# A change to a kernel

A Trainium2 kernel in raw Bass. Each change is traced through the code before it is run; then its result is given, and at the end why.

## The inputs

From the reference program:

~~~python
kernel_name = 'mk_recurrent_d1_jaxref_r8_3ca12a'
~~~

The reference program's inputs, by name, type and shape:

~~~text
L0_attn_x: float32 [8, 512, 128]
L0_attn_ln1_w: float32 [128]
L0_attn_ln1_b: float32 [128]
L0_attn_in_proj_w: float32 [644, 128]
L0_attn_conv_w: float32 [384, 4]
L0_attn_conv_b: float32 [384]
L0_attn_dt_bias: float32 [4]
L0_attn_A_log: float32 [4]
L0_attn_D: float32 [4]
L0_attn_norm_w: float32 [256]
L0_attn_out_proj_w: float32 [128, 256]
L0_attn_ln2_w: float32 [128]
L0_attn_ln2_b: float32 [128]
L0_attn_mlp_w1: float32 [512, 128]
L0_attn_mlp_b1: float32 [512]
L0_attn_mlp_w2: float32 [128, 512]
L0_attn_mlp_b2: float32 [128]
L0_ffn_n1_w: float32 [128]
L0_ffn_n2_w: float32 [128]
L0_ffn_wq: float32 [128, 128]
L0_ffn_wk: float32 [128, 128]
L0_ffn_wv: float32 [128, 128]
L0_ffn_wo: float32 [128, 128]
L0_ffn_qn_w: float32 [8]
L0_ffn_kn_w: float32 [8]
L0_ffn_gate_w: float32 [4, 128]
L0_ffn_e0_up: float32 [256, 128]
L0_ffn_e0_down: float32 [128, 256]
L0_ffn_e1_w1: float32 [256, 128]
L0_ffn_e1_w2: float32 [256, 128]
L0_ffn_e1_down: float32 [128, 256]
L0_ffn_e2_l1: float32 [256, 128]
L0_ffn_e2_l2: float32 [256, 256]
L0_ffn_e2_l3: float32 [256, 256]
L0_ffn_e2_l4: float32 [128, 256]
L0_ffn_e3_down: float32 [128, 128]
L0_ffn_e3_up: float32 [256, 128]
L0_ffn_e3_out: float32 [128, 256]
~~~

## The kernel

This version passes the check below. Parts that the changes do not touch are left out, as marked.

~~~python
from contextlib import ExitStack
import concourse.bass as bass
from concourse import mybir
F32 = mybir.dt.float32
F32R = mybir.dt.float32r
BF16 = mybir.dt.bfloat16
ALU = mybir.AluOpType
ACT = mybir.ActivationFunctionType
AX = mybir.AxisListType
P = 128
B, L, D = 8, 512, 128
T = L // P
NH, HP, NS = 4, 64, 64
DI = NH * HP
CONV = DI + 2 * NS
TAPS = 4
AH, HD = 16, 8
G = 4
E = 4
MASKED = 32
OC = D - MASKED
EPS = 1e-5
EPS_RMS = 1.1920929e-07
FMAX = 3.4028234663852886e38
NEG = -1e30
EXP_LN = "natural_log_exp_and_others"
UNIT = ((0, 512),), ((0, 512),), ((0, 384),), ((0, 384),), ((0, 256), (256, 128)), ((0, 256), (256, 128))
UNITS = len(UNIT)
MAX_AT = {e: 3 * UNITS + e for e in range(UNITS)}
LAST_MAX = max(MAX_AT)
TAP_AT = {0: (0, 2), 2: (0, 1), 4: (0, 0), 6: (1, 2), 8: (1, 1), 10: (1, 0)}
WEIGHTS_FROM = 5
DT_STEPS = 19
SIGMOID_AT = {5: (0, 1, 2), 11: (3, 4)}
JOIN_AT = {13: (0, 1), 15: (2,)}
XN_AT = {3: (0, 1), 4: (2, 3)}
STATS_AT = 9
NORM_AT = (11, 13, 17)
W_COLS = {}
_at = 0
for _name, _n in (("qkv", 3 * D), ("x", CONV), ("zdt", DI + NH), ("wo", OC), ("op", 2 * D),
                  ("gate", E), ("e0u", 256), ("e3a", 128), ("e2a", 256), ("w1", 512),
                  ("e3b", 256), ("e2b", 512), ("e2c", 512), ("e1a", 256), ("e1b", 256),
# ... lines 44 to 46 left out
W_TOTAL = _at
W_HEAD = W_COLS["zdt"][1]
V_LN1W, V_LN1B, V_N1W, V_LN2W, V_LN2B, V_N2W = range(6)
V_B1, V_NORM, V_CONVB, V_CONVW, V_DCH = 6, 10, 12, 15, 27
V_TOTAL = 29
R_DTB, R_ALOG, R_QN, R_KN, R_B2 = 0, 4, 8, 16, 24
R_TOTAL = 24 + D
def build(nc, x, weights, vectors, rows, consts, out):
    with ExitStack() as ctx:
        def sb(name, shape, dt=F32):
            return ctx.enter_context(nc.sbuf_tensor("sb_" + name, shape, dt))
        def ps(name, shape, dt=F32):
            return ctx.enter_context(nc.psum_tensor(name, shape, dt))
        per, lead, made = {}, {}, []
        def signal(name, per_round, ahead=0):
            sem = ctx.enter_context(nc.semaphore(name))
            per[sem.name], lead[sem.name] = per_round, ahead
            made.append(sem)
            return sem
        def at(sem, r, k):
            return (r + 2 + lead[sem.name]) * per[sem.name] + k
        W = sb("W", [P, W_TOTAL])
        vec = sb("vec", [P, V_TOTAL])
        row = sb("row", [P, R_TOTAL])
        cst = sb("cst", [P, 5 * P + 16])
        ident = cst[:, 0:P]
        upto = cst[:, P:2 * P]
        after = cst[:, 2 * P:3 * P]
        ones = cst[:, 3 * P:4 * P]
        future = cst[:, 4 * P:5 * P]
        before = cst[:, 5 * P:5 * P + 16].rearrange("p (e f) -> p e f", e=E)
        identb = sb("identb", [P, P], BF16)
        maskb = sb("maskb", [P, P], BF16)
        minus_half = sb("minus_half", [P, 8])
        eps = sb("eps", [P, 2])
        wqk = sb("wqk", [P, AH, HD])
        neg_a = sb("neg_a", [P, NH])
        diag_d = sb("diag_d", [P, 2, P])
        def w(name):
            a, b = W_COLS[name]
            return W[:, a:b]
        def w2(name, n):
            return w(name).rearrange("p (h n) -> p h n", n=n)
        xin = sb("xin", [P, T, D])
        xres = sb("xres", [P, T, D])
        xn = sb("xn", [P, T, D])
        xa = sb("xa", [P, T, D])
        xaT = sb("xaT", [P, L])
        xbT = sb("xbT", [P, L])
        st6 = sb("st6", [P, T, 6])
        mv = sb("mv", [P, T, 2])
        lnv = sb("lnv", [P, 8, T])
        ratio = sb("ratio", [P, T])
        qk = sb("qk", [P, T, 2, AH, HD])
# ... lines 101 to 116 left out
        cm = sb("cm", [P, L])
        xact = sb("xact", [P, 3, L])
        cT = sb("cT", [P, L])
        zraw = sb("zraw", [P, T, DI + NH])
        zs = zraw[:, :, 0:DI]
        sp = sb("sp", [P, 10, T, NH])
        dt = sb("dt", [P, T, NH])
        dta = sb("dta", [P, T, NH])
        dec = sb("dec", [P, 3, T, NH])
        es = sb("es", [P, 2, NH, P])
        cs = sb("cs", [P, T, 32])
# ... lines 128 to 135 left out
        wm = sb("wm", [P, 2, NH, P])
        xdt = sb("xdt", [P, 2, DI])
        xw = sb("xw", [P, 2, DI])
        btok = sb("btok", [P, 2, NS])
        hst = sb("hst", [P, DI])
        hdec = sb("hdec", [NS, DI])
        yc = sb("yc", [P, 2, DI])
        yz = sb("yz", [P, 2, DI])
        junk = sb("junk", [P, 2, DI])
        yss = sb("yss", [P, T])
        ry = sb("ry", [P, 3, T])
# ... lines 147 to 171 left out
        S_all = ps("S", [P, 4, L])
        S = [S_all[:, 2 * i:2 * i + 2, :] for i in range(2)]
        R = [ps(f"R{i}", [P, L]) for i in range(4)]
        def bank(i):
            return S_all[:, i, :]
        c_loaded = signal("c_loaded", 0)
        wh_loaded = signal("wh_loaded", 0)
        wt_loaded = signal("wt_loaded", 0)
        op_scaled = signal("op_scaled", 0)
        x_loaded = signal("x_loaded", 16, 1)
        xres_loaded = signal("xres_loaded", 16)
        c_moved = signal("c_moved", 16)
        m_moved = [signal(f"m_moved{g}", 4 * 16) for g in range(G)]
        out_stored = signal("out_stored", 16)
        last_silu = signal("last_silu", 0)
        last_join = signal("last_join", 0)
        last_stored = signal("last_stored", 0)
        pool_set = signal("pool_set", 0)
        dve_set = signal("dve_set", 0)
        act_set = signal("act_set", 0)
        pool_passed = signal("pool_passed", 0)
        dve_passed = signal("dve_passed", 0)
        sp_passed = signal("sp_passed", 0)
        made.clear()
        qkv_ps = signal("qkv_ps", T)
        xbc_ps = signal("xbc_ps", 3)
        z_ps = signal("z_ps", T)
        op_ps = signal("op_ps", 1)
        ot_ps = signal("ot_ps", G - 1)
        ot3_ps = signal("ot3_ps", 1)
        aoT_ps = signal("aoT_ps", 1)
        wo_ps = signal("wo_ps", 1)
        xfT_ps = signal("xfT_ps", 1)
        x1T_ps = signal("x1T_ps", 1)
        gate_ps = signal("gate_ps", 1)
        up_ps = signal("up_ps", 19)
        qkT_ps = signal("qkT_ps", 2 * G)
        s_ps = signal("s_ps", G * UNITS)
        mT_ps = signal("mT_ps", G // 2)
        e_ps = signal("e_ps", G * UNITS)
        pv_ps = signal("pv_ps", G * UNITS)
        cum_ps = signal("cum_ps", 1)
        csT_ps = signal("csT_ps", 1)
        seg_ps = signal("seg_ps", T)
        xt_ps = signal("xt_ps", T)
        y_ps = signal("y_ps", T)
        hn_ps = signal("hn_ps", T - 1)
        yT_ps = signal("yT_ps", T)
        mlp_ps = signal("mlp_ps", 1)
        moe_ps = signal("moe_ps", T)
        xaT_ps = signal("xaT_ps", 1, 1)
        pe_sems = made[:]
        made.clear()
        ry_sb = signal("ry_sb", 2)
        r2_sb = signal("r2_sb", 2)
        r3_sb = signal("r3_sb", 2)
        qkv_sb = signal("qkv_sb", T)
        sq_sb = signal("sq_sb", 1)
        xc_sb = signal("xc_sb", 3)
# ... lines 231 to 261 left out
        x2_sb = signal("x2_sb", 2)
        nqk_sb = signal("nqk_sb", 3)
        lo_sb = signal("lo_sb", 1)
        xf_sb = signal("xf_sb", 1)
        x1n_sb = signal("x1n_sb", 1)
        gate_sb = signal("gate_sb", 6)
        wts_sb = signal("wts_sb", 13)
        rec_sb = signal("rec_sb", 2)
        kT_sb = signal("kT_sb", G)
        conv_dve = signal("conv_dve", 2 * (TAPS - 1))
        mx_sb = signal("mx_sb", G * UNITS)
        mhl_sb = signal("mhl_sb", 2 * G)
        h1_sb = signal("h1_sb", 2)
        sv_sb = signal("sv_sb", 1)
        cs_sb = signal("cs_sb", 2)
        moe_sb = signal("moe_sb", T * E)
        gr_sb = signal("gr_sb", 1 + T)
        og_sb = signal("og_sb", 3)
        xn_sb = signal("xn_sb", 1)
        xdt_sb = signal("xdt_sb", T)
        gm_sb = signal("gm_sb", T)
        wm_sb = signal("wm_sb", T)
        yc_sb = signal("yc_sb", 2 * (T - 1))
        yz_sb = signal("yz_sb", T)
        h_sb = signal("h_sb", 1 + 2 * (T - 2))
        stat_sb = signal("stat_sb", 2, 1)
        xab_sb = signal("xab_sb", 1, 1)
        dve_sems = made[:]
        made.clear()
        x1b_sb = signal("x1b_sb", 1)
        qw_sb = signal("qw_sb", 1)
        conv_pool = signal("conv_pool", 2 * TAPS - 1)
        spa_sb = signal("spa_sb", 3)
        segr_sb = signal("segr_sb", 1)
        pm_sb = signal("pm_sb", G * UNITS)
        xw_sb = signal("xw_sb", T - 1)
        rn_sb = signal("rn_sb", 10, 1)
        dt_sb = signal("dt_sb", DT_STEPS)
        pool_sems = made[:]
        block = ctx.enter_context(nc.Block())
        def pair_of_exp(e):
            return e % 2 if e > LAST_MAX else 1
        def cols_of(u):
            return UNIT[u][-1][0] + UNIT[u][-1][1]
        def heads_of(u):
            return (0, 1) if u % 2 == 0 else (2, 3)
        @block.sync
        def _(sp_e):
# ... lines 310 to 319 left out
            def move_maxima(g):
                for j in range(4):
                    sp_e.dma_start(qT[32 * j + 24:32 * j + 26, g, :].bitcast(F32),
                                   mT[8 * (g % 2) + 2 * j:8 * (g % 2) + 2 * j + 2, g // 2, :].bitcast(F32))\
                        .then_inc(m_moved[g], 16)
            def rnd(r, tail, head, nxt):
# ... lines 326 to 329 left out
                if head:
                    sp_e.wait_ge(mT_sb, at(mT_sb, r, 1))
                    move_maxima(0)
                    move_maxima(1)
                    sp_e.wait_ge(y_ps, at(y_ps, r, 0))
                    sp_e.sem_inc(sp_passed, 1)
                    sp_e.wait_ge(conv_sb, at(conv_sb, r, 1))
                    sp_e.dma_start(cT[0:NS, :], xact[NS:2 * NS, 2, :]).then_inc(c_moved, 16)
                    sp_e.wait_ge(xn_sb, at(xn_sb, r, 1))
                    sp_e.sem_inc(sp_passed, 1)
# ... lines 340 to 344 left out
                    move_maxima(3)
                if tail and head:
                    sp_e.wait_ge(og_sb, at(og_sb, r, 3))
                    sp_e.dma_start(out[r].rearrange("(t p) c -> p t c", p=P), xres[:])\
                        .then_inc(out_stored, 16)
            rnd(-1, False, True, 1)
            with sp_e.Fori(0, B - 2) as r:
                rnd(r, True, True, r + 2)
            rnd(B - 2, True, True, B - 1)
            rnd(B - 1, True, False, None)
# ... lines 355 to 360 left out
        def _(pe):
            def mm(o, lhsT, rhs, start=True, stop=True):
                return pe.matmul(o, lhsT, rhs, start=start, stop=stop, skip_group_check=True)
            def transposes(o, src):
                for t in range(T):
                    i = pe.transpose(o[:, t * P:(t + 1) * P], src(t), ident)
                return i
            def prep_a(r):
                pe.wait_ge(xab_sb, at(xab_sb, r, 1))
                pe.wait_ge(seg_sb, at(seg_sb, r, T))
                transposes(R[1], lambda t: xa[:, t, :]).then_inc(xaT_ps, 1)
# ... lines 372 to 388 left out
            def max_scores(r, m):
                g, u = m // UNITS, m % UNITS
                if m == 3 * UNITS:
                    pe.wait_ge(dec_sb, at(dec_sb, r, 1))
                else:
                    pe.wait_ge(mx_sb, at(mx_sb, r, m))
                for at_col, n in UNIT[u]:
                    i = n // P - 1
                    for b in range(2):
                        j = 32 * heads_of(u + 1)[b]
                        mm(S[0][:, b, at_col:at_col + n], qT[j:j + 32, g, i * P:(i + 1) * P],
                           kT[j:j + 32, g, 0:n], at_col == 0, False)
            def mask_scores(r, m):
                u = m % UNITS
                first, ends = UNIT[u][0][1] - P, cols_of(u)
                for b in range(2):
                    o = mm(S[0][:, b, first:ends].rearrange("p (i n) -> p i n", n=P), identb[:],
                           maskb[:].unsqueeze(1).broadcast_to([P, (ends - first) // P, P]), False, True)
                o.then_inc(s_ps, 1)
            def turn_maxima(r, pair, o):
                pe.wait_ge(mhl_sb, at(mhl_sb, r, 4 * pair + 4))
                if pair:
                    pe.wait_ge(yz_sb, at(yz_sb, r, 1))
                for t in range(T):
                    i = pe.transpose(o[0:16, t * P:(t + 1) * P],
                                     mhl[:, t, 2 * pair:2 * pair + 2].rearrange("p g j x -> p (g j x)"), ident)
                i.then_inc(mT_ps, 1)
# ... lines 416 to 429 left out
            def exp_scores_of_four(r, e):
                g, u = e // UNITS, e % UNITS
                pe.wait_ge(p_sb, at(p_sb, r, e))
                if e == LAST_MAX + 1:
                    pe.wait_ge(mx_sb, at(mx_sb, r, G * UNITS))
                if u == 0:
                    pe.wait_ge(m_moved[g], at(m_moved[g], r, 64))
                for at_col, n in UNIT[u]:
                    for j in range(4):
                        o = mm(bank(j)[:, at_col:at_col + n], kT[32 * j:32 * j + 32, g, L - n:L - n + P],
                               qT[32 * j:32 * j + 32, g, L - n:L])
                o.then_inc(e_ps, 2)
            def weigh_values(r, e):
# ... lines 443 to 450 left out
                for at_col, n in UNIT[u]:
                    i = T - n // P
                    for j in range(4):
                        o = mm(R[0][32 * j:32 * j + 32, i * P:L], va[:, i, 4 * g + j, :],
                               pr[:, (e + j // 2) % 4, j % 2, at_col:at_col + n], i == 0, i == T - 1)
                o.then_inc(pv_ps, 2)
            def turn_values(r, g):
                pe.wait_ge(oT_sb, at(oT_sb, r, g + 1))
                pe.wait_ge(yz_sb, at(yz_sb, r, g + 1))
                if g == 0:
                    pe.wait_ge(mT_sb, at(mT_sb, r, 2))
                for t in range(T):
                    i = pe.transpose(R[3][:, t * P:(t + 1) * P], oT[:, g % 2, t * P:(t + 1) * P], ident)
                i.then_inc(ot_ps, 1)
            def cumulate(r):
                pe.wait_ge(dt_sb, at(dt_sb, r, DT_STEPS))
                pe.wait_ge(mx_sb, at(mx_sb, r, 3 * UNITS))
                flat = dta[:].rearrange("p c h -> p (c h)")
                for n, lhs in enumerate((upto, after, ones)):
                    i = mm(S[0][:, 0, 16 * n:16 * n + 16], lhs, flat)
                i.then_inc(cum_ps, 1)
            def turn_sums(r):
                pe.wait_ge(cs_sb, at(cs_sb, r, 2))
                pe.wait_ge(act_up, at(act_up, r, 17))
                pe.transpose(R[1][:, 0:P], cs[:].rearrange("p c k -> p (c k)"), ident).then_inc(csT_ps, 1)
            def segments(r, c):
# ... lines 477 to 486 left out
                else:
                    pe.wait_ge(h_sb, at(h_sb, r, 2 * c - 1))
                mm(R[1][:, :], seg_l[:, c, :], seg_r[:].rearrange("p h t -> p (h t)")).then_inc(seg_ps, 1)
            def scan_inputs(r, c):
                s = slice(c * P, (c + 1) * P)
                pe.wait_ge(conv_sb, at(conv_sb, r, 1))
                pe.wait_ge(c_moved, at(c_moved, r, 16))
                if c == 0:
                    pe.wait_ge(moe_sb, at(moe_sb, r, E))
                else:
                    pe.wait_ge(yT_sb, at(yT_sb, r, c))
                for n in range(3):
                    pe.transpose(R[2][:, n * P:(n + 1) * P], xact[:, n, s], ident)
                mm(R[2][:, 3 * P:4 * P], xact[:, 2, s], cT[:, s]).then_inc(xt_ps, 1)
            def scan_outputs(r, c):
                s = slice(c * P, (c + 1) * P)
                pe.wait_ge(xdt_sb, at(xdt_sb, r, c + 1))
                if c == 0:
                    pe.wait_ge(moe_sb, at(moe_sb, r, 2 * E))
                else:
                    pe.wait_ge(h_sb, at(h_sb, r, 2 * c - 1))
                    pe.wait_ge(ao_sb, at(ao_sb, r, 2 * c))
                    mm(R[3][:, DI:2 * DI], cT[:, s], hst[:], True, False)
                for n in range(2):
                    mm(R[3][:, n * P:(n + 1) * P], xact[:, n, s], diag_d[:, n, :], c == 0 and n == 0, False)
                pe.wait_ge(wm_sb, at(wm_sb, r, c + 1))
                for h in range(NH):
                    i = mm(R[3][:, h * HP:(h + 1) * HP], wm[:, c % 2, h, :],
                           xdt[:, c % 2, h * HP:(h + 1) * HP], False, True)
                i.then_inc(y_ps, 1)
            def new_state(r, c):
                pe.wait_ge(xw_sb, at(xw_sb, r, c + 1))
                pe.wait_ge(gm_sb, at(gm_sb, r, c + 1))
                pe.wait_ge(seg_sb, at(seg_sb, r, c + 1))
                mm(R[1][0:NS, 0:DI], btok[:, c % 2, :], xw[:, c % 2, :]).then_inc(hn_ps, 1)
            def turn_y(r, c):
                pe.wait_ge(yz_sb, at(yz_sb, r, c + 1))
                pe.wait_ge(gm_sb, at(gm_sb, r, c + 1))
                for n in range(2):
                    i = pe.transpose(R[2][:, n * P:(n + 1) * P], yz[:, c % 2, n * P:(n + 1) * P], ident)
                i.then_inc(yT_ps, 1)
            def ring_free(r, k):
                if k == 0:
                    pe.wait_ge(xfT_sb, at(xfT_sb, r, 1))
# ... lines 531 to 548 left out
            def up(r, k, name, n, src, ins=None):
                ring_free(r, k)
                if ins is not None:
                    pe.wait_ge(act_up, at(act_up, r, ins))
                if len(src) == 1:
                    lhs = [w(name)[:, n * P:(n + 1) * P]]
                else:
                    lhs = [w2(name, 256)[:, kk, n * P:(n + 1) * P] for kk in range(2)]
                for kk, (a, b) in enumerate(zip(lhs, src)):
                    i = mm(R[k % 4][:, :], a, b, kk == 0, kk == len(src) - 1)
                i.then_inc(up_ps, 1)
            def experts_down(r, t, head):
                ring_free(r, 22 + t)
                if t == 0:
                    pe.wait_ge(act_up, at(act_up, r, 17))
                    pe.wait_ge(h1_sb, at(h1_sb, r, 2))
                if t == 3 and head:
                    pe.wait_ge(segl_sb, at(segl_sb, r, 1 + T))
                for e, (h, name) in enumerate(((h0, "e0d"), (h1, "e1d"), (h2c, "e2d"), (h3b, "e3d"))):
                    for n in range(2):
                        i = mm(R[(22 + t) % 4][:, e * OC:(e + 1) * OC], h[:, n, t * P:(t + 1) * P],
                               w2(name, OC)[:, n, :], n == 0, n == 1)
                i.then_inc(moe_ps, 1)
            def project_x(r, n):
                pe.wait_ge(qkv_sb, at(qkv_sb, r, n + 1))
                mm(bank(n), w("x")[:, n * P:(n + 1) * P], xaT[:]).then_inc(xbc_ps, 1)
            def project_z(r, n):
                t = (3, 0, 1, 2)[n]
                if n == 0:
                    pe.wait_ge(qkv_sb, at(qkv_sb, r, T))
                else:
                    pe.wait_ge(xc_sb, at(xc_sb, r, n))
                mm(bank(t)[:, 0:DI + NH], xaT[:, t * P:(t + 1) * P], w("zdt")).then_inc(z_ps, 1)
            def project_qkv(r, t):
                mm(bank(t)[:, 0:3 * D], xbT[:, t * P:(t + 1) * P], w("qkv")).then_inc(qkv_ps, 1)
            def dense(o, n):
                for _ in range(n):
                    mm(o, ident, cst[:, 0:256])
            def stage_b(r, tail, head):
# ... lines 588 to 663 left out
                def m_group(g, part):
                    if head:
                        max_scores_of_four(r, g, part)
                        if not tail:
                            dense(R[0][:, 0:256], 4 if part == 0 else 3)
# ... lines 669 to 707 left out
                if tail:
# ... lines 709 to 711 left out
                    else:
                        pe.wait_ge(act_up, at(act_up, r, 12))
                    mm(R[19 % 4][:, :], w("e1b")[:, P:2 * P], xfT[:]).then_inc(up_ps, 1)
                if tail:
                    ring_free(r, 20)
# ... lines 717 to 740 left out
            def stage_a(r):
                scan_inputs(r, 0)
                for e in range(G * UNITS):
# ... lines 744 to 751 left out
                    if e == 2:
                        segments(r, 0)
                    if u == 0 and g > 0:
                        weigh_values(r, e - 2)
                        turn_y(r, g - 1)
                        if g == 1:
                            turn_maxima(r, 1, R[3])
                        segments(r, g)
                    if g == 0 and u == 3:
                        weigh_values(r, 0)
                    if u == 2 and g > 0:
                        weigh_values(r, e - 2)
                        turn_values(r, g - 1)
                        scan_inputs(r, g)
                    if u == 4:
# ... lines 767 to 771 left out
                        if 0 < g < T - 1:
                            new_state(r, g)
                    if g == 0 and u == 5:
                        new_state(r, 0)
                        weigh_values(r, 2)
                weigh_values(r, G * UNITS - 2)
                pe.wait_ge(xbT_sb, at(xbT_sb, r, 1))
                pe.wait_ge(p_sb, at(p_sb, r, G * UNITS))
                project_qkv(r, 0)
                turn_y(r, T - 1)
            for sem in pe_sems:
                pe.sem_inc(sem, per[sem.name])
            for sem in (op_ps, ot3_ps, aoT_ps, wo_ps, xfT_ps, x1T_ps, gate_ps, up_ps, mlp_ps, moe_ps):
                pe.sem_inc(sem, per[sem.name])
            pe.wait_ge(c_loaded, 48)
            pe.wait_ge(pool_set, 11)
            pe.wait_ge(dve_set, 13)
            pe.wait_ge(xab_sb, at(xab_sb, -2, 1))
            transposes(R[1], lambda t: xa[:, t, :]).then_inc(xaT_ps, 1)
            pe.wait_ge(wh_loaded, 16)
            pe.wait_ge(xbT_sb, at(xbT_sb, -1, 0))
            project_qkv(-1, 0)
            stage_b(-1, False, True)
            stage_a(-1)
            pe.wait_ge(wt_loaded, 16)
            pe.wait_ge(op_scaled, 2)
            with pe.Fori(0, B - 1) as r:
                stage_b(r, True, True)
                stage_a(r)
            stage_b(B - 1, True, False)
        @block.scalar
        def _(act):
            def evac_qkv(r):
                act.wait_ge(rn_sb, at(rn_sb, r, 0))
                act.wait_ge(lo_sb, at(lo_sb, r, 0))
                act.wait_ge(pv_ps, at(pv_ps, r, 0))
                for t in range(T):
                    act.wait_ge(qkv_ps, at(qkv_ps, r, t + 1))
                    act.activation(qk[:, t].rearrange("p a h d -> p (a h d)"), bank(t)[:, 0:2 * D], ACT.Copy,
                                   scale=ratio[:, t:t + 1])
                    act.activation(va[:, t, :, 0:HD],
                                   bank(t)[:, 2 * D:3 * D].rearrange("p (h d) -> p h d", h=AH),
                                   ACT.Copy, scale=ratio[:, t:t + 1]).then_inc(qkv_sb, 1)
            def evac_maxima(r, pair, o):
                act.wait_ge(mT_ps, at(mT_ps, r, pair + 1))
                for g in (2 * pair, 2 * pair + 1):
                    act.wait_ge(m_moved[g], at(m_moved[g], r, 0))
                act.activation(mT[:, pair, :], o[0:16, :], ACT.Copy).then_inc(mT_sb, 1)
            def evac_values(r, g):
                act.wait_ge(pv_ps, at(pv_ps, r, UNITS * (g + 1)))
                if g == 1:
                    act.wait_ge(ot3_ps, at(ot3_ps, r, 1))
                else:
                    act.wait_ge(ot_ps, at(ot_ps, r, g - 1 if g else 0))
                act.activation(oT[:, g % 2, :], R[0][:, :], ACT.Copy).then_inc(oT_sb, 1)
            def evac_y(r, c):
                act.wait_ge(yT_ps, at(yT_ps, r, c + 1))
                act.wait_ge(op_ps, at(op_ps, r, 1))
                act.activation(yT[:, :, c * P:(c + 1) * P], R[2][:, 0:DI].rearrange("p (n t) -> p n t", n=2),
                               ACT.Copy).then_inc(yT_sb, 1)
            def evac_a(r):
                act.wait_ge(xaT_ps, at(xaT_ps, r, 1))
                act.wait_ge(z_ps, at(z_ps, r, T))
                act.activation(xaT[:], R[1][:, :], ACT.Identity, bias=vec[:, V_LN1B:V_LN1B + 1],
                               scale=vec[:, V_LN1W:V_LN1W + 1]).then_inc(xaT_sb, 1)
            def evac_b(r):
                act.wait_ge(qkv_ps, at(qkv_ps, r, T))
                act.activation(xbT[:], R[1][:, :], ACT.Copy,
                               scale=vec[:, V_N1W:V_N1W + 1]).then_inc(xbT_sb, 1)
            def hidden(r, k, dst, func, bias=0.0):
                act.wait_ge(up_ps, at(up_ps, r, k + 1 if k < 15 else k))
                act.activation(dst, R[k % 4][:, :], func, bias=bias).then_inc(act_up, 1)
            def inverse_root(r, src, steps, sig, scale, which):
                act.activation(steps[:, 0, :], src, ACT.Ln, scale=scale,
                               bias=eps[:, which:which + 1]).then_inc(sig, 1)
                act.wait_ge(sig, at(sig, r, 1))
                act.activation(steps[:, 1, :], steps[:, 0, :], ACT.Exp, scale=-0.5).then_inc(sig, 1)
            def gate_exp(r):
                act.wait_ge(gate_sb, at(gate_sb, r, 6))
                act.wait_ge(wts_sb, at(wts_sb, r, 0))
                act.activation(gt[:, 5], gt[:, 4], ACT.Exp).then_inc(gexp_sb, 1)
            def evac_xc(r, n):
                act.wait_ge(xbc_ps, at(xbc_ps, r, n + 1))
                act.activation(xc[:, n, 3:L + 3], bank(n), ACT.Copy).then_inc(xc_sb, 1)
            def evac_z(r, n):
                t = (3, 0, 1, 2)[n]
                act.wait_ge(z_ps, at(z_ps, r, n + 1))
                act.activation(zraw[:, t, :], bank(t)[:, 0:DI + NH], ACT.Copy).then_inc(z_sb, 1)
            def stage_b(r, tail, head):
                if tail:
# ... lines 862 to 951 left out
                if head:
                    evac_maxima(r, 0, R[3])
                    act.wait_ge(conv_dve, at(conv_dve, r, 2 * (TAPS - 1)))
                    act.wait_ge(conv_pool, at(conv_pool, r, 2 * TAPS - 1))
                    act.wait_ge(y_ps, at(y_ps, r, 0))
                    act.wait_ge(c_moved, at(c_moved, r, 0))
                    act.activation(xact[:], cv[:], ACT.Silu).then_inc(conv_sb, 1)
                if tail:
                    act.wait_ge(h1_sb, at(h1_sb, r, 0))
                    act.wait_ge(y_ps, at(y_ps, r, 0))
                    hidden(r, 16, h1a[:, 0], ACT.Silu)
                    hidden(r, 17, h1a[:, 1], ACT.Silu)
# ... lines 964 to 967 left out
            def exponentiate(r, e):
                act.wait_ge(e_ps, at(e_ps, r, e + 1))
                act.wait_ge(pv_ps, at(pv_ps, r, e - 3))
                n = cols_of(e % UNITS)
                act.activation(pr[:, e % 4, :, 0:n], S[pair_of_exp(e)][:, :, 0:n], ACT.Exp).then_inc(p_sb, 1)
            def negative_exp(r):
                act.wait_ge(moe_sb, at(moe_sb, r, T * E))
                act.wait_ge(og_sb, at(og_sb, r, 0))
                act.activation(gs[:], x2[:], ACT.Exp, scale=-1.0).then_inc(gs_sb, 1)
            def square_y(r, c):
                act.wait_ge(yz_sb, at(yz_sb, r, c + 1))
                act.wait_ge(ry_sb, at(ry_sb, r, 1))
                act.wait_ge(yss_sb, at(yss_sb, r, c - 1))
                act.wait_ge(x2ss_sb, at(x2ss_sb, r, 1))
                act.activation(junk[:, c % 2, :], yz[:, c % 2, :], ACT.Square,
                               accum_out=yss[:, c:c + 1]).then_inc(yss_sb, 1)
            def stage_a(r, tail):
                act.preload_act_table_set(EXP_LN)
                act.wait_ge(cum_ps, at(cum_ps, r, 1))
                act.wait_ge(h_sb, at(h_sb, r, 0))
                act.wait_ge(yc_sb, at(yc_sb, r, 0))
                act.wait_ge(xw_sb, at(xw_sb, r, 0))
                act.activation(dec[:].rearrange("p a c h -> p (a c h)"), S[0][:, 0, 0:48],
# ... lines 991 to 1045 left out
        def _(dve):
            tt, ts, stt = dve.tensor_tensor, dve.tensor_scalar, dve.scalar_tensor_tensor
            def vcol(n):
                return vec[:, n:n + 1]
            def values(r, g, turned, done):
                view = R[3][:, :].rearrange("p (t j x) -> p t j x", t=T, j=4)
                dve.wait_ge(turned, at(turned, r, g + 1 if g < 3 else 1))
                dve.wait_ge(aoT_ps, at(aoT_ps, r, 1 if g < 3 else 0))
                dve.reciprocal(rden[:], view[:, :, :, HD]).then_inc(done, 1)
                dve.wait_ge(done, at(done, r, 2 * g + 1 if g < 3 else 1))
                tt(ao[:, :, 32 * g:32 * g + 32].rearrange("p t (j d) -> p t j d", j=4),
                   view[:, :, :, 0:HD], rden[:].unsqueeze(3).broadcast_to([P, T, 4, HD]),
                   ALU.mult).then_inc(done, 1)
            def maxima(r, m):
                g, u = m // UNITS, m % UNITS
                heads = heads_of(u) if g < 3 else heads_of(u + 1)
                found = S[u % 2 if g < 3 else 0]
                dve.wait_ge(s_ps, at(s_ps, r, m + 1))
                for at_col, n in UNIT[u]:
                    o = dve.tensor_reduce(mx[:, n // P - 1, g, heads[0]:heads[1] + 1],
                                          found[:, :, at_col:at_col + n], AX.X, ALU.max, negate=True)
                o.then_inc(mx_sb, 1)
            def split_maxima(r, g):
                dve.wait_ge(mx_sb, at(mx_sb, r, UNITS * (g + 1)))
                dve.wait_ge(mT_ps, at(mT_ps, r, g // 2 - 1))
                dve.tensor_copy(mhl[:, :, g, :, 0].bitcast(F32R), mx[:, :, g, :]).then_inc(mhl_sb, 1)
                dve.wait_ge(mhl_sb, at(mhl_sb, r, 2 * g + 1))
                tt(mhl[:, :, g, :, 1], mx[:, :, g, :], mhl[:, :, g, :, 0],
                   ALU.subtract).then_inc(mhl_sb, 1)
            def conv_tap(r, n, k):
                if k == TAPS - 2:
                    dve.wait_ge(conv_act, at(conv_act, r, n + 1))
                else:
                    dve.wait_ge(conv_dve, at(conv_dve, r, (TAPS - 1) * n + 2 - k))
                stt(out=cv[:, n], in0=xc[:, n, k:k + L], scalar=vcol(V_CONVW + TAPS * n + k), in1=cv[:, n],
                    op0=ALU.mult, op1=ALU.add).then_inc(conv_dve, 1)
            def stats(r):
                dve.wait_ge(x_loaded, at(x_loaded, r, 16))
                for t in range(T):
                    i = dve.bn_stats(st6[:, t, :], xin[:, t, :])
                i.then_inc(stat_sb, 1)
                dve.wait_ge(stat_sb, at(stat_sb, r, 1))
                dve.sem_inc(dve_passed, 1)
                for t in range(T):
                    i = dve.bn_aggr(mv[:, t, :], st6[:, t, :])
                i.then_inc(stat_sb, 1)
            def norms(r):
                dve.wait_ge(rn_sb, at(rn_sb, r, 8))
                dve.wait_ge(xaT_ps, at(xaT_ps, r, 0))
                for t in range(T):
                    i = ts(xa[:, t, :], xin[:, t, :], mv[:, t, 0:1], lnv[:, 5, t:t + 1],
                           ALU.subtract, ALU.mult)
                i.then_inc(xab_sb, 1)
# ... lines 1099 to 1164 left out
            def step_ratio(r):
                dve.wait_ge(spe_sb, at(spe_sb, r, 1))
                dve.wait_ge(dt_sb, at(dt_sb, r, 0))
                ts(sp[:, 3], sp[:, 2], 2.0, None, ALU.add).then_inc(rec_sb, 1)
                yield
                dve.wait_ge(rec_sb, at(rec_sb, r, 1))
                dve.reciprocal(sp[:, 4], sp[:, 3]).then_inc(rec_sb, 1)
                yield
            def stage_b(r, tail, head):
# ... lines 1174 to 1225 left out
                for a in range(2):
                    if head:
                        parts = tokqk[:, :, a, :, 0:2 * HD * (1 + a)]
                        dve.tensor_copy(
                            parts.rearrange("p t h (n d) -> p t h n d", d=HD)[:, :, :, ::1 + a].bitcast(F32R),
                            sq[:, :, a].unsqueeze(3).broadcast_to([P, T, AH, 2, HD])).then_inc(nqk_sb, 1)
                if head:
                    dve.wait_ge(nqk_sb, at(nqk_sb, r, 3))
# ... lines 1234 to 1275 left out
                for t in range(T):
                    if tail:
                        dve.wait_ge(moe_ps, at(moe_ps, r, t + 1))
                        for e in range(E):
                            if e:
                                dve.wait_ge(moe_sb, at(moe_sb, r, E * t + e))
                            else:
                                dve.wait_ge(wts_sb, at(wts_sb, r, 13))
                            stt(out=x2[:, t, MASKED:D], in0=R[(22 + t) % 4][:, e * OC:(e + 1) * OC],
                                scalar=wts[:, t, e:e + 1], in1=x2[:, t, MASKED:D],
                                op0=ALU.mult, op1=ALU.add).then_inc(moe_sb, 1)
                    if head and t < 2:
                        maxima(r, MAX_AT[t])
            def sums_in_parts(r):
                total = S[0][:, 0, 0:T * NH].rearrange("p (c h) -> p c h", h=NH).unsqueeze(2)\
                    .broadcast_to([P, T, 2, NH])
                parts = cs[:, :, 0:16].rearrange("p c (x y h) -> p c x y h", x=2, y=2)
                dve.wait_ge(dec_sb, at(dec_sb, r, 1))
                dve.wait_ge(csT_ps, at(csT_ps, r, 0))
                dve.tensor_copy(parts[:, :, :, 0].bitcast(F32R), total).then_inc(cs_sb, 1)
                dve.wait_ge(cs_sb, at(cs_sb, r, 1))
                tt(parts[:, :, :, 1], total, parts[:, :, :, 0], ALU.subtract).then_inc(cs_sb, 1)
            def sigmoid(r, step):
                if step == 0:
                    dve.wait_ge(gs_sb, at(gs_sb, r, 1))
                    ts(gs[:], gs[:], 1.0, None, ALU.add).then_inc(gr_sb, 1)
                else:
                    dve.wait_ge(gr_sb, at(gr_sb, r, 1))
                    dve.reciprocal(gs[:, step - 1, :], gs[:, step - 1, :]).then_inc(gr_sb, 1)
            def join(r, step):
                if step == 0:
                    dve.wait_ge(gr_sb, at(gr_sb, r, 1 + T))
                    tt(gs[:], x2[:], gs[:], ALU.mult).then_inc(og_sb, 1)
                elif step == 1:
                    dve.wait_ge(sv_sb, at(sv_sb, r, 1))
                    dve.wait_ge(og_sb, at(og_sb, r, 1))
                    tt(gs[:], x1[:], gs[:], ALU.mult).then_inc(og_sb, 1)
                else:
                    dve.wait_ge(og_sb, at(og_sb, r, 2))
                    dve.wait_ge(xres_loaded, at(xres_loaded, r, 16))
                    tt(xres[:], gs[:], xres[:], ALU.add).then_inc(og_sb, 1)
            def scan_products(r, c):
                dve.wait_ge(xt_ps, at(xt_ps, r, c + 1))
                dve.wait_ge(dt_sb, at(dt_sb, r, DT_STEPS))
                dve.wait_ge(y_ps, at(y_ps, r, c - 1))
                dve.wait_ge(xw_sb, at(xw_sb, r, c - 1 if c >= 2 else 0))
                dve.wait_ge(hn_ps, at(hn_ps, r, c - 1 if c >= 2 else 0))
                tt(xdt[:, c % 2, :].rearrange("p (h d) -> p h d", h=NH),
                   R[2][:, 0:DI].rearrange("p (h d) -> p h d", h=NH),
                   dt[:, c, :].unsqueeze(2).broadcast_to([P, NH, HP]), ALU.mult).then_inc(xdt_sb, 1)
                dve.tensor_copy(btok[:, c % 2, :], R[2][:, DI:DI + NS])
                tt(gm[:, c % 2, :], R[2][:, 3 * P:4 * P], upto, ALU.mult).then_inc(gm_sb, 1)
            def scan_weights(r, c):
                dve.wait_ge(seg_sb, at(seg_sb, r, c + 1))
                dve.wait_ge(gm_sb, at(gm_sb, r, c + 1))
                dve.wait_ge(y_ps, at(y_ps, r, c - 1))
                stt(out=wm[:, c % 2], in0=es[:, c % 2], scalar=1.0,
                    in1=gm[:, c % 2, :].unsqueeze(1).broadcast_to([P, NH, P]),
                    op0=ALU.min, op1=ALU.mult).then_inc(wm_sb, 1)
            def scan_combine(r, c):
                dve.wait_ge(y_ps, at(y_ps, r, c + 1))
                dve.wait_ge(zs_sb, at(zs_sb, r, 1))
                dve.wait_ge(yT_ps, at(yT_ps, r, c - 1))
                dve.wait_ge(yss_sb, at(yss_sb, r, c - 1))
                if c == 0:
                    y = R[3][:, 0:DI]
                else:
                    tt(yc[:, 0, :].rearrange("p (h d) -> p h d", h=NH),
                       R[3][:, DI:2 * DI].rearrange("p (h d) -> p h d", h=NH),
                       dec[:, 0, c, :].unsqueeze(2).broadcast_to([P, NH, HP]), ALU.mult)\
                        .then_inc(yc_sb, 1)
                    dve.wait_ge(yc_sb, at(yc_sb, r, 2 * c - 1))
                    tt(yc[:, 1, :], R[3][:, 0:DI], yc[:, 0, :], ALU.add).then_inc(yc_sb, 1)
                    dve.wait_ge(yc_sb, at(yc_sb, r, 2 * c))
                    y = yc[:, 1, :]
                tt(yz[:, c % 2, :], y, zraw[:, c, 0:DI], ALU.mult).then_inc(yz_sb, 1)
            def scan_state(r, c):
                dve.wait_ge(hn_ps, at(hn_ps, r, c + 1))
                if c == 0:
                    dve.tensor_copy(hst[0:NS, :], R[1][0:NS, 0:DI]).then_inc(h_sb, 1)
                else:
                    tt(hdec[:].rearrange("p (h d) -> p h d", h=NH),
                       hst[0:NS, :].rearrange("p (h d) -> p h d", h=NH),
                       dec[0:NS, 2, c, :].unsqueeze(2).broadcast_to([NS, NH, HP]),
                       ALU.mult).then_inc(h_sb, 1)
                    dve.wait_ge(h_sb, at(h_sb, r, 2 * c))
                    tt(hst[0:NS, :], R[1][0:NS, 0:DI], hdec[:], ALU.add).then_inc(h_sb, 1)
            def stage_a(r, tail):
                dve.wait_ge(rn_sb, at(rn_sb, r, 0))
                for e in range(G * UNITS):
                    g, u = e // UNITS, e % UNITS
                    if u == 5:
                        scan_combine(r, g)
                    if e in MAX_AT and e > 1:
                        maxima(r, MAX_AT[e])
                        if MAX_AT[e] % UNITS == UNITS - 1:
                            split_maxima(r, MAX_AT[e] // UNITS)
                    if u == 2 and g >= 1:
                        values(r, g - 1, ot_ps, ao_sb)
                    if u == (2 if g else 1):
                        scan_products(r, g)
                    if u == (3 if g else 2):
                        scan_weights(r, g)
                    if u == 5 and g < T - 1:
                        scan_state(r, g)
                    for t in XN_AT.get(e, ()):
# ... lines 1382 to 1403 left out
            dve.tensor_reduce(seg_low[:], by_part[:, :, 0:8], AX.X, ALU.add).then_inc(dve_set, 1)
            dve.tensor_reduce(seg_high[:], by_part[:, :, 8:16], AX.X, ALU.add, negate=True).then_inc(dve_set, 1)
            dve.wait_ge(dve_set, 4)
            dve.tensor_reduce(seg_sums[:, 0:1], seg_low[:], AX.X, ALU.add).then_inc(dve_set, 1)
            dve.tensor_reduce(seg_sums[:, 1:2], seg_high[:], AX.X, ALU.add, negate=True).then_inc(dve_set, 1)
            dve.tensor_reduce(sp[:, 0], by_part[:, :, 0:16].rearrange("p c (m h) -> p c h m", h=NH),
                              AX.X, ALU.add).then_inc(dve_set, 1)
            dve.wait_ge(dve_set, 7)
            dve.tensor_reduce(seg_head[:], sp[:, 0].rearrange("p c h -> p h c"), AX.X,
                              ALU.add).then_inc(dve_set, 1)
            ts(wqk[:], row[:, R_QN:R_QN + HD].unsqueeze(1).broadcast_to([P, AH, HD]), HD ** -0.5, None,
               ALU.mult).then_inc(dve_set, 1)
            dve.wait_ge(dve_set, 9)
            tt(wqk[:], wqk[:], row[:, R_KN:R_KN + HD].unsqueeze(1).broadcast_to([P, AH, HD]),
               ALU.mult).then_inc(dve_set, 1)
            for n in range(2):
                ts(diag_d[:, n, :], ident, vcol(V_DCH + n), None, ALU.mult).then_inc(dve_set, 1)
            dve.wait_ge(act_set, 1)
            ts(neg_a[:], neg_a[:], -1.0, None, ALU.mult).then_inc(dve_set, 1)
            norms(-2)
            dve.wait_ge(dve_set, 13)
            stage_b(-1, False, True)
            dve.wait_ge(wt_loaded, 16)
            for n in range(2):
                ts(w2("op", D)[:, n, :], w2("op", D)[:, n, :], vcol(V_NORM + n), None,
                   ALU.mult).then_inc(op_scaled, 1)
            stage_a(-1, False)
            with dve.Fori(0, B - 1) as r:
                stage_b(r, True, True)
                stage_a(r, True)
            stage_b(B - 1, True, False)
            dve.wait_ge(sv_sb, at(sv_sb, B - 1, 1))
            dve.wait_ge(xres_loaded, at(xres_loaded, B - 1, 16))
            for t in range(T):
                dve.wait_ge(last_silu, t + 1)
                tt(gs[:, t, :], x1[:, t, :], gs[:, t, :], ALU.mult).then_inc(last_join, 1)
# ... lines 1440 to 1442 left out
        def _(pool):
# ... lines 1444 to 1475 left out
            def stage_b(r, tail, head):
                if head:
                    pool.wait_ge(sq_sb, at(sq_sb, r, 1))
                    tt(qk[:, :, 0].rearrange("p t h d -> p t (h d)"), qk[:, :, 0].rearrange("p t h d -> p t (h d)"),
                       wqk[:].rearrange("p h d -> p (h d)").unsqueeze(1).broadcast_to([P, T, D]),
                       ALU.mult).then_inc(qw_sb, 1)
                    pool.wait_ge(lo_sb, at(lo_sb, r, 1))
                    pool.sem_inc(pool_passed, 1)
                    pool.wait_ge(z_sb, at(z_sb, r, T))
                    pool.sem_inc(pool_passed, 1)
                    pool.wait_ge(dt_sb, at(dt_sb, r, 0))
                    tt(sp[:, 0], zraw[:, :, DI:DI + NH],
                       row[:, R_DTB:R_DTB + NH].unsqueeze(1).broadcast_to([P, T, NH]),
                       ALU.add).then_inc(spa_sb, 1)
                    pool.wait_ge(spa_sb, at(spa_sb, r, 1))
                    pool.sem_inc(pool_passed, 1)
                    ts(sp[:, 1], sp[:, 0], 0.0, 2.0, ALU.max, ALU.mult).then_inc(spa_sb, 1)
                    pool.wait_ge(spa_sb, at(spa_sb, r, 2))
                    tt(sp[:, 1], sp[:, 1], sp[:, 0], ALU.subtract).then_inc(spa_sb, 1)
                if tail:
                    pool.wait_ge(x1n_sb, at(x1n_sb, r, 1))
                    pool.sem_inc(pool_passed, 1)
                    tt(x1[:], x1[:], row[:, R_B2:R_B2 + D].unsqueeze(1).broadcast_to([P, T, D]),
                       ALU.add).then_inc(x1b_sb, 1)
                if head:
                    pool.wait_ge(xc_sb, at(xc_sb, r, 3))
                    pool.sem_inc(pool_passed, 1)
                    pool.wait_ge(conv_sb, at(conv_sb, r, 0))
                    pool.sem_inc(pool_passed, 1)
                    n = 2
                    ts(cv[:, n], xc[:, n, 3:3 + L], vec[:, V_CONVW + 4 * n + 3:V_CONVW + 4 * n + 4],
                       vec[:, V_CONVB + n:V_CONVB + n + 1], ALU.mult, ALU.add).then_inc(conv_pool, 1)
                    for i, k in enumerate((2, 1, 0)):
                        tap = V_CONVW + 4 * n + k
                        if i:
                            pool.wait_ge(conv_pool, at(conv_pool, r, 2 * i + 1))
                            pool.sem_inc(pool_passed, 1)
                        ts(cm[:], xc[:, n, k:k + L], vec[:, tap:tap + 1], 0.0, ALU.mult,
                           ALU.add).then_inc(conv_pool, 1)
                        pool.wait_ge(conv_pool, at(conv_pool, r, 2 * i + 2))
                        tt(cv[:, n], cv[:, n], cm[:], ALU.add).then_inc(conv_pool, 1)
                    time_steps(r)
# ... lines 1518 to 1548 left out
            def stage_a(r, tail):
# ... lines 1550 to 1552 left out
                tt(seg_r[:], seg_v[:].unsqueeze(1).broadcast_to([P, NH, P]),
                   seg_head[:].unsqueeze(2).broadcast_to([P, NH, P]), ALU.mult).then_inc(segr_sb, 1)
                for e in range(G * UNITS):
                    g, u = e // UNITS, e % UNITS
# ... lines 1557 to 1588 left out
            pool.memset(cs[:], 0.0).then_inc(pool_set, 1)
            pool.memset(cT[:], 0.0).then_inc(pool_set, 1)
            pool.memset(hst[:], 0.0).then_inc(pool_set, 1)
            for step in range(3):
                first_norms(-2, step)
# ... lines 1594 to 1606 left out
def kernel(**inputs):
# ... lines 1608 to 1612 left out
    def halves(m, n):
        return np.concatenate([m[i * P:(i + 1) * P] for i in range(n)], axis=1)
# ... lines 1615 to 1638 left out
    def cols(v, n=1):
        return v.reshape(n, P).T
# ... lines 1641 to 1646 left out
    at = np.arange(P)
# ... lines 1648 to 1654 left out
    aps = [nc.dram_tensor(n, v.shape, mybir.dt.from_np(v.dtype), kind="ExternalInput").ap()
           for n, v in arrays.items()]
    out = nc.dram_tensor("out", (B, L, D), F32, kind="ExternalOutput").ap()
# ... lines 1658 to 1661 left out
~~~

## The check

Each version is built for the chip and then run in the instruction-level simulator with its race detector on. The run must end, and the outputs must be finite and agree with the reference within bounds. A version can fail by a data race, a semaphore race, a deadlock, NaN or inf, wrong values, a read of memory that it has not written, or a refusal by the build. The simulator fills memory that was never written with NaN and refuses most reads of bytes that still belong to an earlier tile.

## Change 1, to the kernel above

~~~diff
--- before.py
+++ after.py
@@ -82,6 +82,8 @@
         wqk = sb("wqk", [P, AH, HD])
         neg_a = sb("neg_a", [P, NH])
         diag_d = sb("diag_d", [P, 2, P])
+        drow = sb("drow", [P, DI])
+        xd = sb("xd", [P, DI])
         def w(name):
             a, b = W_COLS[name]
             return W[:, a:b]
@@ -188,6 +190,8 @@
         last_stored = signal("last_stored", 0)
         pool_set = signal("pool_set", 0)
         dve_set = signal("dve_set", 0)
+        drow_ps = signal("drow_ps", 0)
+        drow_set = signal("drow_set", 0)
         act_set = signal("act_set", 0)
         pool_passed = signal("pool_passed", 0)
         dve_passed = signal("dve_passed", 0)
@@ -274,6 +278,7 @@
         h1_sb = signal("h1_sb", 2)
         sv_sb = signal("sv_sb", 1)
         cs_sb = signal("cs_sb", 2)
+        xd_sb = signal("xd_sb", T)
         moe_sb = signal("moe_sb", T * E)
         gr_sb = signal("gr_sb", 1 + T)
         og_sb = signal("og_sb", 3)
@@ -281,7 +286,7 @@
         xdt_sb = signal("xdt_sb", T)
         gm_sb = signal("gm_sb", T)
         wm_sb = signal("wm_sb", T)
-        yc_sb = signal("yc_sb", 2 * (T - 1))
+        yc_sb = signal("yc_sb", 1 + 2 * (T - 1))
         yz_sb = signal("yz_sb", T)
         h_sb = signal("h_sb", 1 + 2 * (T - 2))
         stat_sb = signal("stat_sb", 2, 1)
@@ -507,12 +512,10 @@
                     pe.wait_ge(h_sb, at(h_sb, r, 2 * c - 1))
                     pe.wait_ge(ao_sb, at(ao_sb, r, 2 * c))
                     mm(R[3][:, DI:2 * DI], cT[:, s], hst[:], True, False)
-                for n in range(2):
-                    mm(R[3][:, n * P:(n + 1) * P], xact[:, n, s], diag_d[:, n, :], c == 0 and n == 0, False)
                 pe.wait_ge(wm_sb, at(wm_sb, r, c + 1))
                 for h in range(NH):
                     i = mm(R[3][:, h * HP:(h + 1) * HP], wm[:, c % 2, h, :],
-                           xdt[:, c % 2, h * HP:(h + 1) * HP], False, True)
+                           xdt[:, c % 2, h * HP:(h + 1) * HP], c == 0 and h == 0, True)
                 i.then_inc(y_ps, 1)
             def new_state(r, c):
                 pe.wait_ge(xw_sb, at(xw_sb, r, c + 1))
@@ -789,6 +792,10 @@
             pe.wait_ge(xab_sb, at(xab_sb, -2, 1))
             transposes(R[1], lambda t: xa[:, t, :]).then_inc(xaT_ps, 1)
             pe.wait_ge(wh_loaded, 16)
+            for n in range(2):
+                i = mm(R[0][:, n * P:(n + 1) * P], ones, diag_d[:, n, :])
+            i.then_inc(drow_ps, 1)
+            pe.wait_ge(drow_set, 1)
             pe.wait_ge(xbT_sb, at(xbT_sb, -1, 0))
             project_qkv(-1, 0)
             stage_b(-1, False, True)
@@ -1332,22 +1339,25 @@
                 stt(out=wm[:, c % 2], in0=es[:, c % 2], scalar=1.0,
                     in1=gm[:, c % 2, :].unsqueeze(1).broadcast_to([P, NH, P]),
                     op0=ALU.min, op1=ALU.mult).then_inc(wm_sb, 1)
+                tt(xd[:], R[2][:, 0:DI], drow[:], ALU.mult).then_inc(xd_sb, 1)
             def scan_combine(r, c):
                 dve.wait_ge(y_ps, at(y_ps, r, c + 1))
                 dve.wait_ge(zs_sb, at(zs_sb, r, 1))
                 dve.wait_ge(yT_ps, at(yT_ps, r, c - 1))
                 dve.wait_ge(yss_sb, at(yss_sb, r, c - 1))
-                if c == 0:
-                    y = R[3][:, 0:DI]
-                else:
-                    tt(yc[:, 0, :].rearrange("p (h d) -> p h d", h=NH),
-                       R[3][:, DI:2 * DI].rearrange("p (h d) -> p h d", h=NH),
-                       dec[:, 0, c, :].unsqueeze(2).broadcast_to([P, NH, HP]), ALU.mult)\
-                        .then_inc(yc_sb, 1)
-                    dve.wait_ge(yc_sb, at(yc_sb, r, 2 * c - 1))
-                    tt(yc[:, 1, :], R[3][:, 0:DI], yc[:, 0, :], ALU.add).then_inc(yc_sb, 1)
+                skip = xd[:]
+                dve.wait_ge(xd_sb, at(xd_sb, r, c + 1))
+                if c > 0:
+                    for h in range(NH):
+                        hs = slice(h * HP, (h + 1) * HP)
+                        i = stt(out=yc[:, 0, hs], in0=R[3][:, DI + h * HP:DI + (h + 1) * HP],
+                                scalar=dec[:, 0, c, h:h + 1], in1=xd[:, hs], op0=ALU.mult, op1=ALU.add)
+                    i.then_inc(yc_sb, 1)
                     dve.wait_ge(yc_sb, at(yc_sb, r, 2 * c))
-                    y = yc[:, 1, :]
+                    skip = yc[:, 0, :]
+                tt(yc[:, 1, :], R[3][:, 0:DI], skip, ALU.add).then_inc(yc_sb, 1)
+                dve.wait_ge(yc_sb, at(yc_sb, r, 2 * c + 1))
+                y = yc[:, 1, :]
                 tt(yz[:, c % 2, :], y, zraw[:, c, 0:DI], ALU.mult).then_inc(yz_sb, 1)
             def scan_state(r, c):
                 dve.wait_ge(hn_ps, at(hn_ps, r, c + 1))
@@ -1421,6 +1431,9 @@
             dve.wait_ge(act_set, 1)
             ts(neg_a[:], neg_a[:], -1.0, None, ALU.mult).then_inc(dve_set, 1)
             norms(-2)
+            dve.wait_ge(drow_ps, 1)
+            dve.tensor_copy(drow[:], R[0][:, 0:DI]).then_inc(drow_set, 1)
+            dve.wait_ge(drow_set, 1)
             dve.wait_ge(dve_set, 13)
             stage_b(-1, False, True)
             dve.wait_ge(wt_loaded, 16)
~~~

### Trace

1. Hunks in order.
- H1: new SBUF tensors `drow`, `xd`, each [128, 256] fp32.
- H2: one-shot semaphores `drow_ps`, `drow_set`, declared before `made.clear()`.
- H3: `xd_sb`, T = 4 per round, in `dve_sems`.
- H4: `yc_sb` goes from 6 to 7 per round.
- H5: `scan_outputs` drops the two `diag_d` matmuls into R[3]; start flag moves to `c == 0 and h == 0`.
- H6: PE prologue: `ones` times `diag_d` into R[0][:, 0:256], increments `drow_ps`, waits `drow_set`.
- H7: `scan_weights` reads R[2][:, 0:DI] into `xd`, increments `xd_sb`.
- H8: `scan_combine` adds `xd`; new `yc_sb` counts.
- H9: DVE prologue copies R[0] into `drow`.

2. H1 space. Growth is 2 x 1024 bytes per partition; `W_TOTAL` and several tensors are left out, so the total cannot be formed. Three more semaphores against the 256 on the core, of which some are reserved, is small.

3. H6/H9, prologue. Can the handshake hang? PE waits `xab_sb` at(-2,1), given by `norms(-2)`, which DVE runs before `wait_ge(drow_ps, 1)`. PE has waited `dve_set` 13, which covers both `diag_d` writes. PE waits `wh_loaded`, issues the two matmuls, DVE copies, PE passes `drow_set`. No cycle among printed lines. Both matmuls carry start=True in one bank: the second clears bits, not data, and nothing accumulates. Value: sum over k of diag_d[k, n, j] = D[n*128+j] on every partition, the row wanted. `pe.wait_ge(drow_set, 1)` keeps later R[0] writes (`dense`, `weigh_values`) behind the copy. Closed.

4. H5, accumulation flags. Does each head block overwrite? c = 0: h = 0 starts, clearing the whole bank's bits on all four quadrants; h = 1..3 find clear bits in columns 64..255 and overwrite. c = 1..3: the state matmul into columns 256..511 starts and clears the bank; the four head matmuls overwrite columns 0..255. This is the first-matmul-only idiom of the Trainium skill, "PSUM — Partial Sum Buffer". The removed loop held no waits. Its removal means PE no longer reads `xact` in `scan_outputs`; `y_ps` comes later than the remaining reads in `scan_inputs`, so the ACT wait `y_ps` at(r,0) still guards `xact`.

5. H4/H8, `yc_sb` counts. c = 0: one increment, value 1, wait 2*0+1 = 1. c = 1: stt gives 2, wait 2; add gives 3, wait 3. c = 3: 6, then 7. Total 7 = 1 + 2*3. ACT's `wait_ge(yc_sb, at(yc_sb, r, 0))` scales with `per`. The seeding of `dve_sems` is left out. `xd_sb`: `scan_weights` runs once per group, value c+1, waited at c+1. Consistent.

6. H8 operands. The stt has one PSUM tensor input, one SBUF input, an SBUF pointer scalar [128,1] fp32, all from partition 0; legal. The value dec*state + xd + R[3][:, 0:DI] equals the former sum. `xd` is written under its own name before `wait_ge(xd_sb, c+1)`. Rewriting `xd` at chunk c+1 follows `wait_ge(yc_sb, 2c+1)` on DVE, which is after the last read of `xd` by chunk c. `dec` is read as before. This side is sound.

7. H7, the new read of R[2]. Writer: `scan_inputs(r, c)` transposes into columns 0..383 and increments `xt_ps`; `scan_products` waits `xt_ps` c+1 earlier on DVE, so the read sees chunk c's data. Which PE writes to R[2] come next, and what do they wait on?
- `turn_y(r, c)` writes R[2][:, 0:256] after `yz_sb` c+1 and `gm_sb` c+1. `yz_sb` c+1 is incremented in `scan_combine` after `wait_ge(xd_sb, c+1)`, so this write is behind the read.
- `scan_inputs(r, c+1)` waits `yT_sb` c+1, from `evac_y(c)`, after `turn_y(c)`. Behind the read as well.
- After c = 3, `turn_y(r, 3)` follows the same chain; later users of R[2] in `stage_b` come after it on PE.

8. Is `turn_y(r, c-1)` able to land between `scan_inputs(c)` and the read? PE order: g = 1, u = 0: `turn_y(0)`; u = 2: `scan_inputs(1)`. g = 2, u = 0: `turn_y(1)`. It is issued before `scan_inputs(c)`, so no.

9. Chunk 0 is special: `scan_inputs(r, 0)` is issued at the top of `stage_a`, and DVE reads at e = 1 (`scan_products`) and now e = 2 (`scan_weights`). Does any other engine touch R[2] in that window? Expert banks: `experts_down` t = 0 uses R[22 % 4] = R[2], and `scan_inputs` c = 0 waits `moe_sb` E, the DVE reads of it. t = 1, 2, 3 use R[3], R[0], R[1]. `hidden(r, 16)` and `hidden(r, 17)` read R[0] and R[1]. k = 14 and 18 map to R[2], guarded by `ring_free`, partly left out, and lie in `stage_b` before `experts_down(0)`. In `stage_a` the other printed PE users of the R banks are: `segments`, `new_state`, `prep_a` on R[1]; `turn_maxima`, `turn_values`, `scan_outputs` on R[3]; `weigh_values` on R[0]. None is on R[2].

10. ACT on R[2]. `evac_y(c)` reads columns 0..255 after `yT_ps` c+1. The read for `xd` at chunk c precedes `turn_y(c)`, hence `evac_y(c)`. The read at chunk c+1 follows `xt_ps` c+2, which follows `yT_sb` c+1, the completion of `evac_y(c)`. No bank collision between ACT and DVE.

11. Neighbours on DVE. The `xd` product follows the `wm_sb` stt; it reads R[2] and `drow`, writes `xd`, and shares nothing with `wm`. `drow` was waited by `dve.wait_ge(drow_set, 1)`. In `scan_combine`, the four stts write disjoint slices of yc[:, 0]; the increment rides on the last, and the Trainium skill, "PSUM — Partial Sum Buffer", states the VectorE queue is strict FIFO. Write of yc[:, 1] at chunk c against its read by the `yz` product at c-1: for c > 0, `wait_ge(yT_ps, c-1)` does not close it, but `y_ps` c+1 follows `scan_inputs(c)` on PE, which followed `turn_y(c-1)` and its wait on `yz_sb` c. For c = 0 the waits `yT_ps` at -1 are of the previous round; `y_ps` at(r,1) comes after the previous round's `turn_y(3)` on PE, which waited `yz_sb` 4. The write of yc[:, 0] at c follows `yc_sb` 2c-1, waited in chunk c-1.

12. R[3] reuse. Its last DVE reader at c = 0 is now the add, before `yz_sb`; `turn_maxima` and `turn_values` wait `yz_sb`, which comes later still. `scan_outputs(c)` waits `h_sb` 2c-1, incremented by `scan_state(c-1)` after `scan_combine(c-1)`.

13. Semaphore races. `drow_ps` and `drow_set` each have one increment and waits at 1. `xd_sb` is incremented and waited on DVE only, with the wait at the exact count. `drow_set` is waited by PE and DVE at the same value.

14. Weighing. No printed line gives a fault. The riskiest new access is the R[2] read in `scan_weights`, closed by `dve.wait_ge(xd_sb, at(xd_sb, r, c + 1))` ahead of the `yz_sb` increment that `turn_y` waits on. Residual risks are SBUF space, which cannot be summed, and the left-out parts of `stage_a`. The forecast is a pass.

Verdict before the run: it passes the check (chance of passing: 82 in 100).

### Result

The version passed the check. It also gave the right result on a Trainium2 chip.

## Why change 1 passed

A near version failed with a data race:

~~~text
PsumBankConflict: PSUM bank conflict (core 0): DVE READ(R3) and the earlier PE WRITE(R3) both use PSUM bank 7, partitions 0-31, and nothing orders them: the earlier instruction is PE instruction #287 and engine DVE is only synchronized with PE instructions through #283.
Prior Instruction I-627 :  PE Matmult out=[dt.float32@R3_set+192:[[512, 128], [1, 64]]] in=[dt.float32@sb_xdt_set+448:[[512, 128], [1, 64]], dt.float32@sb_wm_set+896:[[1024, 128], [1, 128]]] start_tensor_calc=False stop_tensor_calc=True tile_size=(128, 128) tile_position=(0, 0)  update:S[y_ps]++1
[cut]
~~~

From that version to this one (the hunks that bear on the fault; 2 others are left out):

~~~diff
--- before.py
+++ after.py
@@ -217,5 +217,4 @@
         cum_ps = signal("cum_ps", 1)
         csT_ps = signal("csT_ps", 1)
-        yi_ps = signal("yi_ps", T - 1)
         seg_ps = signal("seg_ps", T)
         xt_ps = signal("xt_ps", T)
@@ -513,5 +512,5 @@
                     pe.wait_ge(h_sb, at(h_sb, r, 2 * c - 1))
                     pe.wait_ge(ao_sb, at(ao_sb, r, 2 * c))
-                    mm(R[3][:, DI:2 * DI], cT[:, s], hst[:], True, False).then_inc(yi_ps, 1)
+                    mm(R[3][:, DI:2 * DI], cT[:, s], hst[:], True, False)
                 pe.wait_ge(wm_sb, at(wm_sb, r, c + 1))
                 for h in range(NH):
@@ -1343,4 +1342,5 @@
                 tt(xd[:], R[2][:, 0:DI], drow[:], ALU.mult).then_inc(xd_sb, 1)
             def scan_combine(r, c):
+                dve.wait_ge(y_ps, at(y_ps, r, c + 1))
                 dve.wait_ge(zs_sb, at(zs_sb, r, 1))
                 dve.wait_ge(yT_ps, at(yT_ps, r, c - 1))
@@ -1349,5 +1349,4 @@
                 dve.wait_ge(xd_sb, at(xd_sb, r, c + 1))
                 if c > 0:
-                    dve.wait_ge(yi_ps, at(yi_ps, r, c))
                     for h in range(NH):
                         hs = slice(h * HP, (h + 1) * HP)
@@ -1357,5 +1356,4 @@
                     dve.wait_ge(yc_sb, at(yc_sb, r, 2 * c))
                     skip = yc[:, 0, :]
-                dve.wait_ge(y_ps, at(y_ps, r, c + 1))
                 tt(yc[:, 1, :], R[3][:, 0:DI], skip, ALU.add).then_inc(yc_sb, 1)
                 dve.wait_ge(yc_sb, at(yc_sb, r, 2 * c + 1))
~~~

The weakest place is bank R[3] in `scan_combine`. For c > 0 the new `stt` loop needs only `R[3][:, DI + h * HP:DI + (h + 1) * HP]`, columns 256..511, written by the state matmul. PE then writes columns 0..255 of the same bank with four head matmuls. The Trainium skill, "PSUM — Partial Sum Buffer", gives the rule: two engines collide by bank and quadrant even on disjoint columns, so the guard must cover the bank. `dve.wait_ge(y_ps, at(y_ps, r, c + 1))` at the top of `scan_combine` does that, since `y_ps` rides on the last head matmul. The original kernel had the same wait ahead of its state read.

The near version moved that wait below the loop and gated the loop on `yi_ps`, incremented by the state matmul. The message names I-627: output offset 192 is head 3, `xdt` offset 448 is slot 1, and it updates `y_ps`. DVE was synchronized through #283, four before #287, likely the state matmul. The DVE reader is not printed; the `stt` loop is the only read of R[3] in `scan_combine` that the near version places ahead of the `y_ps` wait. The near version on a chip: not run. The new R[2] read holds because `xd_sb` is waited before the `yz_sb` increment that `turn_y` waits on.

The trace in hindsight. Steps 4, 5 and 7 carried the forecast: the start flags, the `yc_sb` total of 7 and the R[2] chain recount correctly. The trace never tied the `stt` reads of R[3] to the `y_ps` wait; step 6 checked only legality and value, step 12 only later reuse, and step 14 ranked R[2] as riskiest. Step 9 rested on left-out lines of `stage_b`, `ring_free` and `stage_a`. Step 11 took completion order of the four `stt` instructions from the FIFO queue, and step 12 holds for `turn_maxima` only with pair 1. The build settles the SBUF space doubt of step 2; the pass settles the `dve_sems` seeding left open in step 5.

To carry over. When a change rewrites the VectorE reads of a PSUM bank that several matmuls fill in different columns, check that the wait ahead of the first read covers every matmul into the same bank and quadrant that PE does not hold back until after the read, not only the one that wrote the columns being read.
